# A change to a kernel

A Trainium2 kernel in raw Bass. Each change is traced through the code before it is run; then its result is given, and at the end why.

## The inputs

From the reference program:

~~~python
kernel_name = 'mk_conv_preact_d2_conv_nchw64_3ab5a7'
_drawn_inputs = setup_inputs
def setup_inputs(seed: int = 0):
    np.random.seed(seed)
    _w = jnp.asarray
    def _rec_inputs():
        import jax
        import jax.numpy as jnp
        _gk = jax.random.key(seed)
        x = -0.0002091 + 1 * jax.random.normal(jax.random.fold_in(_gk, 1), (32, 64, 112, 112), jnp.float32)
        return x
    x = _rec_inputs()
    def _L0_conv_setup():
        import jax, jax.numpy as jnp
        import numpy as np
        STRIDE = 1
        PADDING = 1
        key = jax.random.key(seed)
        k1, k2 = jax.random.split(key)
        inp = jax.random.normal(k1, (32, 64, 112, 112), dtype=jnp.float32)
        fan_out = 64 * 3 * 3
        weight = jax.random.normal(k2, (64, 64, 3, 3), dtype=jnp.float32) * jnp.sqrt(2.0 / fan_out)
        alpha = jnp.ones((64, 1, 1, 1), dtype=jnp.float32)
        return {'input': inp, 'weight': weight, 'alpha': alpha}
    _L0_conv_all = _L0_conv_setup()
    _L0_conv_in = {k: v for k, v in _L0_conv_all.items() if k in ('weight', 'alpha', )}
    del _L0_conv_all
    def _L1_conv_setup():
        import jax, jax.numpy as jnp
        from jax import lax
        import numpy as np
        B, DIM, HF, H, W, P = (4, 64, 128, 256, 256, 8)
        key = jax.random.key(seed)
        k0, k1, k2, k3, k4 = jax.random.split(key, 5)
        C2 = 2 * HF
        x = jax.random.normal(k0, (B, DIM, H, W), dtype=jnp.float32)
        w_in = jax.random.normal(k1, (C2, DIM), dtype=jnp.float32) * 0.05
        w_dw = jax.random.normal(k2, (C2, 1, 3, 3), dtype=jnp.float32) * 0.1
        fft_filt = 1.0 + 0.1 * jax.random.normal(k3, (C2, 1, 1, P, P // 2 + 1), dtype=jnp.float32)
        w_out = jax.random.normal(k4, (DIM, HF), dtype=jnp.float32) * 0.05
        return {'x': x, 'w_in': w_in, 'w_dw': w_dw, 'fft_filt': fft_filt, 'w_out': w_out}
    _L1_conv_all = _L1_conv_setup()
    _L1_conv_in = {k: v for k, v in _L1_conv_all.items() if k in ('w_in', 'w_dw', 'fft_filt', 'w_out', )}
    del _L1_conv_all
    return {
        "x": x,
        "L0_conv_weight": _L0_conv_in["weight"],
        "L0_conv_alpha": _L0_conv_in["alpha"],
        "L1_conv_w_in": _L1_conv_in["w_in"],
        "L1_conv_w_dw": _L1_conv_in["w_dw"],
        "L1_conv_fft_filt": _L1_conv_in["fft_filt"],
        "L1_conv_w_out": _L1_conv_in["w_out"],
    }
def setup_inputs(seed=0):
    import zlib
    import numpy as np
    out = dict(_drawn_inputs(seed))
    spreads = {'L0_conv_alpha': (1.0, 0.2)}
    factors = {'L1_conv_w_in': 8.0, 'L1_conv_w_dw': 8.0, 'L1_conv_fft_filt': 8.0, 'L1_conv_w_out': 8.0}
    for name, (base, spread) in spreads.items():
        noise = np.random.default_rng([zlib.crc32(name.encode()), seed]).standard_normal(out[name].shape)
        drawn = base * np.exp(spread * noise) if base else spread * noise
        out[name] = jnp.asarray(drawn.astype(out[name].dtype))
    for name, factor in factors.items():
        out[name] = (out[name] * factor).astype(out[name].dtype)
    return out
~~~

## The kernel

This version passes the check below. Parts that the changes do not touch are left out, as marked.

~~~python
import numpy as np
import concourse.bass as bass
from concourse import mybir
from contextlib import ExitStack
F32 = mybir.dt.float32
F16 = mybir.dt.float16
ACT = mybir.ActivationFunctionType
ALU = mybir.AluOpType
AX = mybir.AxisListType
P = 8
C = 64
C2 = 256
HC = 128
ROWS = P
BW = 2 * P
BPX = P * BW
GN_EPS = 1e-5
RING_STRIPS = 4
ALL_TAPS = [(dy, dx) for dy in (-1, 0, 1) for dx in (-1, 0, 1)]
PE_TAPS = [[(0, 0), (0, -1), (0, 1), (-1, 0)], [(0, 0), (0, -1), (0, 1)]]
DVE_TAPS = [[tap for tap in ALL_TAPS if tap not in taps] for taps in PE_TAPS]
def patch_basis():
    r, s = np.meshgrid(np.arange(P), np.arange(P), indexing="ij")
    columns, picks = [], []
    for k2 in range(P // 2 + 1):
        edge = k2 in (0, P // 2)
        for k1 in range(P // 2 + 1 if edge else P):
            angle = 2 * np.pi * (k1 * r + k2 * s) / P
            mirror = (-k1) % P if edge else k1
            for wave in (np.cos(angle), np.sin(angle)):
                norm = np.sqrt((wave ** 2).sum())
# ... lines 32 to 50 left out
def build(nc, x, conv_w, alpha, w_in, w_dw, filt, w_out, forward, inverse, pick, pair, identity, out):
    B, _, H, W = x.shape
    STRIPS = H // ROWS
    NBLK = W // BW
    NPX = ROWS * W
    TILE = NPX // 2
    HALF_ROWS = ROWS // 2
    PITCH = W + 2
    RING = RING_STRIPS * ROWS
    NF = P * (P // 2 + 1)
    IMG = H * W
# ... lines 62 to 64 left out
    with ctx:
        def sb(name, shape, dt=F32):
            return ctx.enter_context(nc.sbuf_tensor(name, shape, dt))
        def sem(name):
            return ctx.enter_context(nc.semaphore(name))
# ... lines 70 to 86 left out
        csign = sb("csign", [128, 4, 3, 128], F16)
        mult = sb("mult", [BPX, C2])
        N_PE = max(len(k) for k in PE_TAPS)
        diag_hi = sb("diag_hi", [HC, 2, N_PE, HC], F16)
        diag_lo = sb("diag_lo", [HC, 2, N_PE, HC], F16)
        X = sb("X", [128, H, W])
        S = sb("S", [128, H + 2, PITCH], F16)
# ... lines 94 to 117 left out
        h16 = sb("h16", [HC, 2, 2, RING, PITCH], F16)
        gel = sb("gel", [HC, NPX])
        g = sb("g", [HC, NPX])
        o = sb("o", [128, 2, NPX])
        PS = ctx.enter_context(nc.psum_tensor("PS", [128, 8, 512], F32))
        bank = [PS[:, i, :] for i in range(8)]
        def banks(a, n):
            return PS[:, a:a + 2, :].rearrange("p a b -> p (a b)")[:, 0:n]
        dma_const = sem("dma_const")
        dma_conv = sem("dma_conv")
        dma_x = [sem(f"dma_x{part}") for part in range(3)]
        dma_out = [sem("dma_out0"), sem("dma_out1")]
        pool_zero = sem("pool_zero")
        pool_lo = sem("pool_lo")
        pool_rstdx = sem("pool_rstdx")
        pool_rstd1 = sem("pool_rstd1")
        pool_xf = sem("pool_xf")
        pool_h = sem("pool_h")
        pool_g = sem("pool_g")
        pool_o = sem("pool_o")
        dve_prep = sem("dve_prep")
        dve_csign = sem("dve_csign")
# ... lines 140 to 149 left out
        pe_dwB = sem("pe_dwB")
        pe_out = sem("pe_out")
        act_sum = sem("act_sum")
        act_statx = sem("act_statx")
# ... lines 154 to 159 left out
        act_gel = sem("act_gel")
        act_g = sem("act_g")
        act_o = sem("act_o")
        dve_statx = sem("dve_statx")
        dve_conv = sem("dve_conv")
        dve_bn = sem("dve_bn")
        dve_stat1 = sem("dve_stat1")
        dve_tap = sem("dve_tap")
        dve_hf = sem("dve_hf")
        N_CONST = 11
        BACK, DW, OUT = 1, 3, 4
        def spread_over(counts):
            steps, j = {}, 0
            for t, n in counts:
                steps[t] = list(range(j, j + n))
                j += n
            assert j == STRIPS
            return steps
        SUM_STEPS = spread_over([(1, 5), (2, 5), (3, 4)])
        SQ_STEPS = spread_over([(4, 5), (5, 5), (6, 4)])
        NORM_STEPS = spread_over([(8, 4), (9, 3), (10, 3), (11, 3), (12, 1)])
        CONV_STEPS = spread_over([(9, 3), (10, 3), (11, 3), (12, 3), (13, 2)])
        MEAN_STEP, VAR_STEP = 4, 7
        LOADS = [(0, 0, 11), (2, 11, 13), (3, 13, 14)]
        CONV_BANK = [0, 1, 7]
        HF_AFTER = 3
        def item(b, t, lag, prev, front):
            if t >= lag:
                return (b, t - lag, 0) if front else None
            return (b - 1, t - lag + STRIPS, 1) if prev else None
        def tap_pieces(s, dy):
            rows = [i for i in range(ROWS) if 0 <= s * ROWS + i + dy < H]
            if len(rows) == ROWS:
                return [(0, ROWS)]
            return [(rows[0], HALF_ROWS), (HALF_ROWS, rows[-1] + 1)]
        TAP_OPS = [[sum(len(tap_pieces(s, dy)) for dy, _ in DVE_TAPS[half]) for half in range(2)]
                   for s in range(STRIPS)]
        TAPS_IMG = sum(map(sum, TAP_OPS))
        def tap_base(s, half):
            return sum(map(sum, TAP_OPS[:s])) + (TAP_OPS[s][0] if half else 0)
        def slot(parity, s):
            return (parity * STRIPS + s) % RING_STRIPS
        block = ctx.enter_context(nc.Block())
        @block.sync
        def _(sp):
            def load_x(b, parity, part):
                rows = slice(LOADS[part][1] * ROWS, LOADS[part][2] * ROWS)
                sp.dma_start(X[parity * C:(parity + 1) * C, rows, :].rearrange("p a b -> p (a b)"),
                             x[b, :, rows, :].rearrange("c a b -> c (a b)")).then_inc(dma_x[part], 16)
            for dst, src in ((c_fwd, forward), (c_inv, inverse), (c_pick, pick), (c_pair, pair), (c_id, identity),
# ... lines 210 to 219 left out
            sp.dma_start(alpha_sb[C:128], alpha).then_inc(dma_conv, 16)
            def image(b, parity, prev, front, more):
                for t in range(STRIPS if front else OUT):
                    if strip := item(b, t, OUT, prev, front):
                        bb, w, back = strip
                        side = slice((parity + back) % 2 * C, ((parity + back) % 2 + 1) * C)
                        sp.wait_ge(pool_o, bb * STRIPS + w + 1)
                        sp.dma_start(out[bb, :, w * ROWS:(w + 1) * ROWS, :].rearrange("c a b -> c (a b)"),
                                     o[side, w % 2, :]).then_inc(dma_out[w % 2], 16)
                    if more and t == 0:
                        sp.wait_ge(act_sum, b * 2 * STRIPS + STRIPS)
                    for part, (step, _, _) in enumerate(LOADS):
                        if more and t == step:
                            load_x(b + 1, 1 - parity, part)
            image(0, 0, False, True, True)
# ... lines 235 to 240 left out
            sp.wait_ge(dma_out[1], B * 16 * (STRIPS // 2))
        @block.gpsimd
        def _(pool):
            nc.gpsimd.memset(S[:], 0.0).then_inc(pool_zero, 1)
            nc.gpsimd.memset(csign[:], 0.0).then_inc(pool_zero, 1)
            nc.gpsimd.memset(statx[:], 0.0).then_inc(pool_zero, 1)
            nc.gpsimd.memset(mv[:], 0.0).then_inc(pool_zero, 1)
            nc.gpsimd.memset(spread[:], 0.0).then_inc(pool_zero, 1)
            nc.gpsimd.memset(xn[:], 0.0).then_inc(pool_zero, 1)
            nc.gpsimd.memset(m_half[:], -0.5).then_inc(pool_zero, 1)
            nc.gpsimd.memset(h[:], 0.0).then_inc(pool_zero, 1)
            nc.gpsimd.memset(h16[:], 0.0).then_inc(pool_zero, 1)
            pool.wait_ge(pool_zero, 9)
            def rstd_x(b):
                pool.wait_ge(dve_statx, b * 4 + 3)
                nc.gpsimd.tensor_tensor(rstdx[:], vex[:], m_half[:], ALU.pow).then_inc(pool_rstdx, 1)
            def rstd_1(b):
                pool.wait_ge(dve_stat1, b * 6 + 5)
                nc.gpsimd.tensor_tensor(rstd1[:], ve1[:], m_half[:], ALU.pow).then_inc(pool_rstd1, 1)
            def low_part(b, parity, j):
                side = slice(parity * C, (parity + 1) * C)
                pool.wait_ge(act_hi, b * STRIPS + j + 1)
                rows = S[side, 1 + j * ROWS:1 + (j + 1) * ROWS, 1:1 + W]
                nc.gpsimd.tensor_tensor(rows, n32[side, j % N32_BUFS], rows, ALU.subtract).then_inc(pool_lo, 1)
            def image(b, parity, prev, front, more):
                for t in range(STRIPS if front else OUT):
                    strip = item(b, t, BACK, prev, front)
                    out_strip = item(b, t, OUT, prev, front)
                    if out_strip:
                        wb, w, back = out_strip
                        if more and t - 1 in NORM_STEPS:
                            pool.wait_ge(pool_lo, (b + 1) * STRIPS + NORM_STEPS[t - 1][-1] + 1)
                        elif front and t == 0:
                            pool.wait_ge(pool_lo, b * STRIPS + STRIPS)
                        if w or prev:
                            pool.wait_ge(pool_o, wb * STRIPS + w)
                        pool.wait_ge(act_g, wb * STRIPS + w + 1)
                        nc.gpsimd.tensor_tensor(g[:], g[:], gel[:], ALU.mult).then_inc(pool_g, 1)
                    if front and t == 0:
                        pool.wait_ge(pool_lo, b * STRIPS + STRIPS)
                        rstd_1(b)
                        pool.wait_ge(pool_rstd1, b + 1)
                    if front:
                        if out_strip:
                            pool.wait_ge(pool_g, wb * STRIPS + w + 1)
                        elif strip:
                            pool.wait_ge(pool_h, 2 * (b * STRIPS + t - 1))
                        if more and t - 1 in NORM_STEPS:
                            pool.wait_ge(pool_lo, (b + 1) * STRIPS + NORM_STEPS[t - 1][-1] + 1)
                        if more and t - 1 == VAR_STEP:
                            pool.wait_ge(pool_rstdx, b + 2)
                        pool.wait_ge(act_xf, b * STRIPS + t + 1)
                        nc.gpsimd.tensor_tensor(xf[C:128], xf32[C:128], xf[C:128], ALU.subtract).then_inc(pool_xf, 1)
                        pool.wait_ge(pool_xf, b * STRIPS + t + 1)
                    if strip:
                        bb, i, h_back = strip
                        row = slot((parity + h_back) % 2, i) * ROWS
                        for half in range(2):
                            pool.wait_ge(act_h16, 2 * (bb * STRIPS + i) + half + 1)
                            nc.gpsimd.tensor_tensor(h16[:, 1, half, row:row + ROWS, 1:1 + W],
                                                    h[:, half, 1 + row:1 + row + ROWS, 1:1 + W],
                                                    h16[:, 0, half, row:row + ROWS, 1:1 + W],
                                                    ALU.subtract).then_inc(pool_h, 1)
                    if out_strip:
                        side = slice((parity + back) % 2 * C, ((parity + back) % 2 + 1) * C)
                        if strip:
                            pool.wait_ge(pool_h, 2 * (strip[0] * STRIPS + strip[1]) + 2)
                        elif not front:
                            pool.wait_ge(pool_g, wb * STRIPS + w + 1)
                        pool.wait_ge(act_o, wb * STRIPS + w + 1)
                        nc.gpsimd.tensor_tensor(o[side, w % 2, :], o[side, w % 2, :],
                                                X[side, w * ROWS:(w + 1) * ROWS, :].rearrange("p r c -> p (r c)"),
                                                ALU.add).then_inc(pool_o, 1)
                    if more and t == VAR_STEP:
                        pool.wait_ge(pool_o, wb * STRIPS + w + 1)
                        rstd_x(b + 1)
                    if more and t in NORM_STEPS:
                        if not out_strip:
                            pool.wait_ge(pool_h, 2 * (b * STRIPS + t))
                        for j in NORM_STEPS[t]:
                            low_part(b + 1, 1 - parity, j)
            rstd_x(0)
            pool.wait_ge(pool_rstdx, 1)
            for j in range(STRIPS):
                low_part(0, 0, j)
            image(0, 0, False, True, True)
            with pool.Fori(0, (B - 2) // 2) as pair_of:
                image(pool.snap(pair_of * 2 + 1), 1, True, True, True)
                image(pool.snap(pair_of * 2 + 2), 0, True, True, True)
            image(B - 1, 1, True, True, False)
            image(B, 0, True, False, False)
        @block.scalar
        def _(act):
            def junk_free(n):
                if not isinstance(n, int) or n >= 2:
                    act.wait_ge(act_sum, n - 1)
            def sum_strip(b, parity, j):
                side = slice(parity * C, (parity + 1) * C)
                for part, (_, first, _) in enumerate(LOADS):
                    if j == first:
                        act.wait_ge(dma_x[part], b * 16 + 16)
                junk_free(b * 2 * STRIPS + j)
                nc.scalar.activation(junk[j % 2 * C:(j % 2 + 1) * C], X[side, j * ROWS:(j + 1) * ROWS, :].rearrange("p a b -> p (a b)"),
                                     ACT.Copy, accum_out=sums[side, 0, j:j + 1]).then_inc(act_sum, 1)
            def square_strip(b, parity, j):
                side = slice(parity * C, (parity + 1) * C)
                if j == 0:
                    act.wait_ge(act_statx, b * 2 + 1)
                junk_free(b * 2 * STRIPS + STRIPS + j)
                nc.scalar.activation(junk[j % 2 * C:(j % 2 + 1) * C], X[side, j * ROWS:(j + 1) * ROWS, :].rearrange("p a b -> p (a b)"),
                                     ACT.Square, bias=ngmx[side], accum_out=sums[side, 1, j:j + 1]).then_inc(act_sum, 1)
            def mean_to_sbuf(b):
                act.wait_ge(pe_statx, b * 2 + 1)
                nc.scalar.mul(ngmx[:], bank[6][:, 0:1], -1.0 / IMG).then_inc(act_statx, 1)
            def variance_to_sbuf(b):
                act.wait_ge(pe_statx, b * 2 + 2)
                nc.scalar.mul(varx[:], bank[6][:, 0:1], 1.0 / IMG).then_inc(act_statx, 1)
            def normalise_strip(b, parity, j):
                side, other = (slice(q * C, (q + 1) * C) for q in (parity, 1 - parity))
                if j == 0:
                    act.wait_ge(dve_statx, b * 4 + 4)
                if j >= N32_BUFS:
                    act.wait_ge(pool_lo, b * STRIPS + j - N32_BUFS + 1)
                src = X[side, j * ROWS:(j + 1) * ROWS, :]
                for dst in (n32[side, j % N32_BUFS], S[other, 1 + j * ROWS:1 + (j + 1) * ROWS, 1:1 + W],
                            S[side, 1 + j * ROWS:1 + (j + 1) * ROWS, 1:1 + W]):
                    last = nc.scalar.activation(dst, src, ACT.Identity, bias=nbx[side], scale=rstdx[side])
                last.then_inc(act_hi, 1)
            def image(b, parity, prev, front, more):
                side = slice(parity * C, (parity + 1) * C)
                def normalise_x1(m):
                    if m == 0:
                        act.wait_ge(dve_stat1, b * 6 + 6)
                    if prev or m:
                        act.wait_ge(pe_xT, b * STRIPS + m)
                    nc.scalar.activation(xn[0:C].rearrange("p k r c -> p r k c"),
                                         X[side, m * ROWS:(m + 1) * ROWS, :].rearrange("p r (k c) -> p r k c", c=BW),
                                         ACT.Identity, bias=nb1[side], scale=rstd1[side]).then_inc(act_xn, 1)
                for t in range(STRIPS if front else OUT):
                    back_strip = item(b, t, BACK, prev, front)
                    out_strip = item(b, t, OUT, prev, front)
                    if out_strip:
                        wb, w, out_back = out_strip
                        act.wait_ge(dve_tap, wb * TAPS_IMG + tap_base(w, 1) + TAP_OPS[w][1])
                        if w or prev:
                            act.wait_ge(pe_out, wb * STRIPS + w)
                        nc.scalar.activation(g[:].rearrange("p (a b) -> p a b", a=2), PS[:, 2:4, 0:TILE],
                                             ACT.Copy).then_inc(act_g, 1)
                    if front and t == 0:
                        normalise_x1(0)
                    if back_strip:
                        bb, i, back = back_strip
                        at = slot((parity + back) % 2, i)
                        row = at * ROWS
                        for half in range(2):
                            if half == 0:
                                if i >= 3:
                                    act.wait_ge(dve_tap, bb * TAPS_IMG + tap_base(i - 2, 0))
                                elif back or prev:
                                    act.wait_ge(dve_tap, (bb - 1) * TAPS_IMG + tap_base(i + STRIPS - 2, 0))
                            act.wait_ge(pe_h, 2 * (bb * STRIPS + i) + half + 1)
                            src = banks(4 + 2 * half, NBLK * BPX).rearrange("p (k r c) -> p k r c", k=NBLK, r=ROWS)
                            if at == 0:
                                nc.scalar.activation(h[:, half, RING + 1, 1:1 + W].rearrange("p (k c) -> p k c", c=BW),
                                                     src[:, :, 0, :], ACT.Copy)
                            if at == RING_STRIPS - 1:
                                nc.scalar.activation(h[:, half, 0, 1:1 + W].rearrange("p (k c) -> p k c", c=BW),
                                                     src[:, :, ROWS - 1, :], ACT.Copy)
                            nc.scalar.activation(
                                h[:, half, 1 + row:1 + row + ROWS, 1:1 + W].rearrange("p r (k c) -> p k r c", c=BW),
                                src, ACT.Copy).then_inc(act_h, 1)
                    dw = item(b, t, DW, prev, front)
                    def gated():
                        bb, s, _ = dw
                        act.wait_ge(dve_tap, bb * TAPS_IMG + tap_base(s, 1))
                        if s or prev:
                            act.wait_ge(pool_g, bb * STRIPS + s)
                        nc.scalar.activation(gel[:].rearrange("p (a b) -> p a b", a=2), PS[:, 0:2, 0:TILE],
                                             ACT.Gelu).then_inc(act_gel, 1)
                    if front:
                        n = t
                        act.wait_ge(pe_xT, b * STRIPS + n + 1)
                        if n or prev:
                            act.wait_ge(pe_xf, b * STRIPS + n)
                        nc.scalar.activation(xT[:], bank[4][:, 0:NBLK * C].rearrange("p (k c) -> p k c", c=C).unsqueeze(2)
                                             .broadcast_to([BPX, NBLK, 2, C]), ACT.Copy).then_inc(act_xT, 1)
                        if more and t == MEAN_STEP:
                            mean_to_sbuf(b + 1)
                        if more and t == VAR_STEP:
                            variance_to_sbuf(b + 1)
                    if dw:
                        gated()
                    if front:
                        act.wait_ge(pe_xf, b * STRIPS + n + 1)
                        if n or prev:
                            act.wait_ge(pe_hf, 2 * (b * STRIPS + n))
                        spectrum = banks(6, NBLK * BPX).rearrange("p (k f) -> p k f", k=NBLK)
                        nc.scalar.activation(xf32[C:128], spectrum[C:128], ACT.Copy)
                        nc.scalar.activation(xf[:], spectrum, ACT.Copy).then_inc(act_xf, 1)
                    if out_strip:
                        side_out = slice((parity + out_back) % 2 * C, ((parity + out_back) % 2 + 1) * C)
                        act.wait_ge(pe_out, wb * STRIPS + w + 1)
                        if w >= 2 or prev:
                            act.wait_ge(dma_out[w % 2], 16 * (wb * (STRIPS // 2) + w // 2))
                        for q in range(2):
                            last = nc.scalar.activation(o[side_out, w % 2, q * TILE:(q + 1) * TILE],
                                                        bank[5][q * C:(q + 1) * C, 0:TILE], ACT.Copy)
                        last.then_inc(act_o, 1)
                    if back_strip:
                        bb, i, back = back_strip
                        for half in range(2):
                            act.wait_ge(act_h, 2 * (bb * STRIPS + i) + half + 1)
                            nc.scalar.activation(h16[:, 0, half, row:row + ROWS, 1:1 + W],
                                                 h[:, half, 1 + row:1 + row + ROWS, 1:1 + W],
                                                 ACT.Copy).then_inc(act_h16, 1)
                    if front and n + 1 < STRIPS:
                        normalise_x1(n + 1)
                    if more:
                        for j in SUM_STEPS.get(t, ()):
                            sum_strip(b + 1, 1 - parity, j)
                        for j in SQ_STEPS.get(t, ()):
                            square_strip(b + 1, 1 - parity, j)
                        for j in NORM_STEPS.get(t, ()):
                            normalise_strip(b + 1, 1 - parity, j)
            for j in range(STRIPS):
                sum_strip(0, 0, j)
            mean_to_sbuf(0)
            for j in range(STRIPS):
                square_strip(0, 0, j)
            variance_to_sbuf(0)
            act.wait_ge(pool_zero, 9)
            for j in range(STRIPS):
                normalise_strip(0, 0, j)
            image(0, 0, False, True, True)
            with act.Fori(0, (B - 2) // 2) as pair_of:
                image(act.snap(pair_of * 2 + 1), 1, True, True, True)
                image(act.snap(pair_of * 2 + 2), 0, True, True, True)
            image(B - 1, 1, True, True, False)
            image(B, 0, True, False, False)
        @block.vector
        def _(dve):
            dve.wait_ge(dma_conv, 48)
            nc.vector.tensor_scalar(cge[:], craw[:], 0.0, 2.0, ALU.is_ge, ALU.mult).then_inc(dve_sq, 1)
            dve.wait_ge(dve_sq, 1)
            dve.wait_ge(pool_zero, 9)
            for d in range(4):
                for odd in range(2):
                    ky = d - odd
# ... lines 489 to 499 left out
            for half in range(2):
                for k, (dy, dx) in enumerate(PE_TAPS[half]):
                    at = (dy + 1) * 3 + dx + 1
                    nc.vector.tensor_scalar(diag_hi[:, half, k, :], c_id[:], wdw_hi[:, half, at:at + 1], None, ALU.mult)
                    nc.vector.tensor_scalar(diag_lo[:, half, k, :], c_id[:], wdw_lo[:, half, at:at + 1], None,
                                            ALU.mult).then_inc(dve_prep, 1)
            dve.wait_ge(pe_mult, 1)
            nc.vector.tensor_copy(mult[:], bank[5][:, 0:C2]).then_inc(dve_prep, 1)
            def sum_statx(b, parity):
                side = slice(parity * C, (parity + 1) * C)
                dve.wait_ge(act_sum, b * 2 * STRIPS + STRIPS)
                nc.vector.reduce_sum(statx[side, 0:1], sums[side, 0, :], axis=AX.X).then_inc(dve_statx, 1)
            def square_statx(b, parity):
                side = slice(parity * C, (parity + 1) * C)
                dve.wait_ge(act_sum, b * 2 * STRIPS + 2 * STRIPS)
                nc.vector.reduce_sum(statx[side, 1:2], sums[side, 1, :], axis=AX.X).then_inc(dve_statx, 1)
            def scale_statx(b):
                dve.wait_ge(act_statx, b * 2 + 2)
                nc.vector.tensor_scalar(vex[:], varx[:], GN_EPS, None, ALU.add).then_inc(dve_statx, 1)
                dve.wait_ge(pool_rstdx, b + 1)
                nc.vector.tensor_tensor(nbx[:], ngmx[:], rstdx[:], ALU.mult).then_inc(dve_statx, 1)
            def taps(bb, parity, s, half, which):
                base = bb * TAPS_IMG + tap_base(s, half)
                k = 0
                for n, (dy, dx) in enumerate(DVE_TAPS[half]):
                    at = (dy + 1) * 3 + dx + 1
                    for i0, i1 in tap_pieces(s, dy):
                        k += 1
                        if n not in which:
                            continue
                        if k > 1:
                            dve.wait_ge(dve_tap, base + k - 1)
                        elif half == 0:
                            dve.wait_ge(pe_dwA, bb * STRIPS + s + 1)
                        else:
                            dve.wait_ge(pe_dwB, bb * STRIPS + s + 1)
                        if dy == 1 and s + 1 < STRIPS and DVE_TAPS[half][n - 1][0] != 1:
# ... lines 537 to 539 left out
                        if i1 - i0 == ROWS:
                            acc = PS[:, 2 * half:2 * half + 2, 0:TILE].rearrange("p a (r c) -> p a r c", c=W)
                            src = src.rearrange("p (a r) c -> p a r c", a=2)
                        else:
                            q = i0 // HALF_ROWS
                            acc = bank[2 * half + q][:, (i0 - q * HALF_ROWS) * W:(i1 - q * HALF_ROWS) * W]
                            acc = acc.rearrange("p (r c) -> p r c", c=W)
                        nc.vector.scalar_tensor_tensor(out=acc, in0=src, scalar=wdw_sb[:, half, at:at + 1], in1=acc,
                                                       op0=ALU.mult, op1=ALU.add).then_inc(dve_tap, 1)
            def convolved(b, parity, strips):
                side = slice(parity * C, (parity + 1) * C)
                def evacuate(pos, j):
                    dve.wait_ge(pe_conv, b * STRIPS + j + 1)
                    for odd in range(2):
                        rows = slice(j * ROWS + odd, (j + 1) * ROWS, 2)
                        nc.vector.scalar_tensor_tensor(
                            out=X[side, rows, :],
                            in0=bank[CONV_BANK[pos % 3]][odd * C:(odd + 1) * C, 0:TILE].rearrange("p (r c) -> p r c", c=W),
                            scalar=alpha_sb[odd * C:(odd + 1) * C], in1=X[side, rows, :],
                            op0=ALU.mult, op1=ALU.add).then_inc(dve_conv, 1)
                def statistics(j):
                    dve.wait_ge(dve_conv, 2 * (b * STRIPS + j) + 2)
                    for k in range(2):
                        row0 = j * ROWS + k * HALF_ROWS
                        nc.vector.bn_stats(bn[side, 2 * j + k, :],
                                           X[side, row0:row0 + HALF_ROWS, :].rearrange("p a b -> p (a b)")).then_inc(dve_bn, 1)
                for first in range(0, len(strips), 3):
                    for pos in range(first, min(first + 2, len(strips))):
                        evacuate(pos, strips[pos])
                    for pos in range(first, min(first + 3, len(strips))):
                        if pos == first + 2:
                            evacuate(pos, strips[pos])
                        statistics(strips[pos])
# ... lines 573 to 577 left out
            def group_variance(b):
                dve.wait_ge(pe_stat1, b * 2 + 1)
                nc.vector.tensor_tensor(dev[:], mv[:, 0:1], bank[2][:, 0:1], ALU.subtract).then_inc(dve_stat1, 1)
                nc.vector.tensor_copy(gm1[:], bank[2][:, 0:1]).then_inc(dve_stat1, 1)
                dve.wait_ge(dve_stat1, b * 6 + 3)
                nc.vector.scalar_tensor_tensor(out=spread[:], in0=dev[:], scalar=dev[:], in1=mv[:, 1:2],
                                               op0=ALU.mult, op1=ALU.add).then_inc(dve_stat1, 1)
            def image(b, parity, prev, front, more):
                side = slice(parity * C, (parity + 1) * C)
                for t in range(STRIPS if front else OUT):
                    dw = item(b, t, DW, prev, front)
                    back_strip = item(b, t, BACK, prev, front)
                    if dw:
                        bb, s, back = dw
                        par = (parity + back) % 2
                        taps(bb, par, s, 0, range(0, 1))
                    if more and t == MEAN_STEP:
                        sum_statx(b + 1, 1 - parity)
                    if more and t == VAR_STEP:
                        square_statx(b + 1, 1 - parity)
                    if more and t == VAR_STEP + 1:
                        scale_statx(b + 1)
                    if t == 0 and front:
                        group_variance(b)
                    if dw and t == 0 and front:
                        taps(bb, par, s, 0, range(1, HF_AFTER))
                    if t == 0 and front:
                        dve.wait_ge(pe_stat1, b * 2 + 2)
                        nc.vector.tensor_scalar(ve1[:], bank[3][:, 0:1], GN_EPS, None, ALU.add).then_inc(dve_stat1, 1)
                    if dw and not (t == 0 and front):
                        taps(bb, par, s, 0, range(1, HF_AFTER))
                    if back_strip:
                        fb, i, _ = back_strip
                        if i or back_strip[2] or prev:
                            dve.wait_ge(pe_h, 2 * (fb * STRIPS + i))
                        for part, (at, k0, k1) in enumerate(((6, 0, 4), (4, 4, NBLK))):
                            dve.wait_ge(pe_hf, 2 * (fb * STRIPS + i) + part + 1)
                            nc.vector.tensor_tensor(
                                hf[:, k0:k1, :], banks(at, (k1 - k0) * C2).rearrange("p (k c) -> p k c", c=C2),
                                mult[:].unsqueeze(1).broadcast_to([BPX, k1 - k0, C2]), ALU.mult).then_inc(dve_hf, 1)
                    if t == 0 and front:
                        dve.wait_ge(pool_rstd1, b + 1)
                        nc.vector.scalar_tensor_tensor(out=nb1[:], in0=gm1[:], scalar=-1.0, in1=rstd1[:],
                                                       op0=ALU.mult, op1=ALU.mult).then_inc(dve_stat1, 1)
                    if dw:
                        taps(bb, par, s, 0, range(HF_AFTER, 9))
                        taps(bb, par, s, 1, range(9))
                    if more and t in CONV_STEPS:
                        convolved(b + 1, 1 - parity, CONV_STEPS[t])
            sum_statx(0, 0)
# ... lines 628 to 637 left out
        def _(pe):
            def mean_x(b):
                pe.wait_ge(dve_statx, b * 4 + 1)
                nc.tensor.matmul(bank[6][:, 0:1], c_pair[:], statx[:, 0:1], start=True, stop=True).then_inc(pe_statx, 1)
            def variance_x(b):
                pe.wait_ge(dve_statx, b * 4 + 2)
                nc.tensor.matmul(bank[6][:, 0:1], c_pair[:], statx[:, 1:2], start=True, stop=True).then_inc(pe_statx, 1)
            def convolution(b, strips, banks01=None, bank7=None):
                for pos, j in enumerate(strips):
                    pe.wait_ge(pool_lo, b * STRIPS + min(j + 2, STRIPS))
                    if pos >= 3:
                        pe.wait_ge(dve_conv, 2 * (b * STRIPS + j - 2))
# ... lines 650 to 653 left out
                    for d in range(4):
                        for kx in range(3):
                            row0 = j * ROWS + d
                            last = nc.tensor.matmul(bank[CONV_BANK[pos % 3]][:, 0:TILE], csign[:, d, kx, :],
                                                    S[:, row0:row0 + ROWS - 1:2, kx:kx + W],
                                                    start=(d == 0 and kx == 0), stop=(d == 3 and kx == 2))
# ... lines 660 to 686 left out
            pe.wait_ge(dve_prep, sum(map(len, PE_TAPS)) + 2)
            def image(b, parity, prev, front, more):
                for t in range(STRIPS if front else OUT):
                    back_strip = item(b, t, BACK, prev, front)
# ... lines 691 to 698 left out
                    if dw:
                        bb, s, back = dw
                        pe.wait_ge(pool_h, 2 * (bb * STRIPS + s) + 2)
                        if conv_done[0] is not None:
                            pe.wait_ge(dve_conv, conv_done[0])
                        if s or prev:
                            pe.wait_ge(act_gel, bb * STRIPS + s)
                        depthwise((parity + back) % 2, s, 0).then_inc(pe_dwA, 1)
                    if t == 0 and front:
                        pe.wait_ge(dve_stat1, b * 6 + 1)
                        if prev:
                            pe.wait_ge(act_g, bb * STRIPS + s)
                        nc.tensor.matmul(bank[2][:, 0:1], c_pair[:], mv[:, 0:1], start=True, stop=True).then_inc(pe_stat1, 1)
                    if back_strip:
# ... lines 713 to 729 left out
                    if dw:
                        bb, s, back = dw
                        if s or prev:
                            pe.wait_ge(act_g, bb * STRIPS + s)
                        depthwise((parity + back) % 2, s, 1).then_inc(pe_dwB, 1)
                    if back_strip:
                        bb, i, _ = back_strip
# ... lines 737 to 743 left out
                    def transposed():
                        if back_strip:
                            pe.wait_ge(act_h, 2 * (back_strip[0] * STRIPS + back_strip[1]) + 1)
                        pe.wait_ge(act_xn, b * STRIPS + t + 1)
                        nc.tensor.transpose(bank[4][:, (NBLK - 1) * C:(NBLK + 1) * C],
                                            xn[:, NBLK - 1].rearrange("p r c -> p (r c)"), c_id[:])
                        for k in range(NBLK - 1):
                            last = nc.tensor.transpose(bank[4][:, k * C:(k + 1) * C],
                                                       xn[0:C, k].rearrange("p r c -> p (r c)"), c_id[0:C, 0:C])
                        last.then_inc(pe_xT, 1)
                    if front:
                        transposed()
                    if out_strip:
                        bb, w, _ = out_strip
                        pe.wait_ge(pool_g, bb * STRIPS + w + 1)
                        if back_strip:
                            pe.wait_ge(act_h, 2 * (back_strip[0] * STRIPS + back_strip[1]) + 1)
                        elif w:
                            pe.wait_ge(act_o, bb * STRIPS + w)
                        for q in range(2):
                            last = nc.tensor.matmul(bank[5][q * C:(q + 1) * C, 0:TILE], wout_sb[:],
                                                    g[:, q * TILE:(q + 1) * TILE], start=True, stop=True)
                        last.then_inc(pe_out, 1)
                    if front:
                        if back_strip:
# ... lines 769 to 790 left out
def kernel(x, L0_conv_weight, L0_conv_alpha, L1_conv_w_in, L1_conv_w_dw, L1_conv_fft_filt, L1_conv_w_out):
# ... lines 792 to 806 left out
    aps = {name: nc.dram_tensor(f"in_{name}", a.shape, F32, kind="ExternalInput").ap() for name, a in arrays.items()}
    out = nc.dram_tensor("out_x", arrays["x"].shape, F32, kind="ExternalOutput").ap()
# ... lines 809 to 812 left out
~~~

## The check

Each version is built for the chip and then run in the instruction-level simulator with its race detector on. The run must end, and the outputs must be finite and agree with the reference within bounds. A version can fail by a data race, a semaphore race, a deadlock, NaN or inf, wrong values, a read of memory that it has not written, or a refusal by the build. The simulator fills memory that was never written with NaN and refuses most reads of bytes that still belong to an earlier tile.

## Change 1, to the kernel above

~~~diff
--- before.py
+++ after.py
@@ -182,6 +182,7 @@
         MEAN_STEP, VAR_STEP = 4, 7
         LOADS = [(0, 0, 11), (2, 11, 13), (3, 13, 14)]
         CONV_BANK = [0, 1, 7]
+        AHEAD = 1
         HF_AFTER = 3
         def item(b, t, lag, prev, front):
             if t >= lag:
@@ -266,24 +267,17 @@
                 for t in range(STRIPS if front else OUT):
                     strip = item(b, t, BACK, prev, front)
                     out_strip = item(b, t, OUT, prev, front)
-                    if out_strip:
-                        wb, w, back = out_strip
-                        if more and t - 1 in NORM_STEPS:
-                            pool.wait_ge(pool_lo, (b + 1) * STRIPS + NORM_STEPS[t - 1][-1] + 1)
-                        elif front and t == 0:
-                            pool.wait_ge(pool_lo, b * STRIPS + STRIPS)
-                        if w or prev:
-                            pool.wait_ge(pool_o, wb * STRIPS + w)
-                        pool.wait_ge(act_g, wb * STRIPS + w + 1)
-                        nc.gpsimd.tensor_tensor(g[:], g[:], gel[:], ALU.mult).then_inc(pool_g, 1)
+                    dw = item(b, t, DW, prev, front)
                     if front and t == 0:
+                        if prev:
+                            pool.wait_ge(pool_g, b * STRIPS - DW)
                         pool.wait_ge(pool_lo, b * STRIPS + STRIPS)
                         rstd_1(b)
                         pool.wait_ge(pool_rstd1, b + 1)
-                    if front:
-                        if out_strip:
-                            pool.wait_ge(pool_g, wb * STRIPS + w + 1)
-                        elif strip:
+                    elif front:
+                        if t > DW or prev:
+                            pool.wait_ge(pool_g, b * STRIPS + t - DW)
+                        elif t > BACK:
                             pool.wait_ge(pool_h, 2 * (b * STRIPS + t - 1))
                         if more and t - 1 in NORM_STEPS:
                             pool.wait_ge(pool_lo, (b + 1) * STRIPS + NORM_STEPS[t - 1][-1] + 1)
@@ -302,21 +296,28 @@
                                                     h16[:, 0, half, row:row + ROWS, 1:1 + W],
                                                     ALU.subtract).then_inc(pool_h, 1)
                     if out_strip:
+                        wb, w, back = out_strip
                         side = slice((parity + back) % 2 * C, ((parity + back) % 2 + 1) * C)
                         if strip:
                             pool.wait_ge(pool_h, 2 * (strip[0] * STRIPS + strip[1]) + 2)
-                        elif not front:
+                        else:
                             pool.wait_ge(pool_g, wb * STRIPS + w + 1)
                         pool.wait_ge(act_o, wb * STRIPS + w + 1)
                         nc.gpsimd.tensor_tensor(o[side, w % 2, :], o[side, w % 2, :],
                                                 X[side, w * ROWS:(w + 1) * ROWS, :].rearrange("p r c -> p (r c)"),
                                                 ALU.add).then_inc(pool_o, 1)
+                    if dw:
+                        bb, s, _ = dw
+                        if out_strip:
+                            pool.wait_ge(pool_o, wb * STRIPS + w + 1)
+                        pool.wait_ge(act_g, bb * STRIPS + s + 1)
+                        nc.gpsimd.tensor_tensor(g[:], g[:], gel[:], ALU.mult).then_inc(pool_g, 1)
                     if more and t == VAR_STEP:
-                        pool.wait_ge(pool_o, wb * STRIPS + w + 1)
                         rstd_x(b + 1)
                     if more and t in NORM_STEPS:
-                        if not out_strip:
-                            pool.wait_ge(pool_h, 2 * (b * STRIPS + t))
+                        pool.wait_ge(pool_g, bb * STRIPS + s + 1)
+                        if t == VAR_STEP:
+                            pool.wait_ge(pool_rstdx, b + 2)
                         for j in NORM_STEPS[t]:
                             low_part(b + 1, 1 - parity, j)
             rstd_x(0)
@@ -379,13 +380,6 @@
                 for t in range(STRIPS if front else OUT):
                     back_strip = item(b, t, BACK, prev, front)
                     out_strip = item(b, t, OUT, prev, front)
-                    if out_strip:
-                        wb, w, out_back = out_strip
-                        act.wait_ge(dve_tap, wb * TAPS_IMG + tap_base(w, 1) + TAP_OPS[w][1])
-                        if w or prev:
-                            act.wait_ge(pe_out, wb * STRIPS + w)
-                        nc.scalar.activation(g[:].rearrange("p (a b) -> p a b", a=2), PS[:, 2:4, 0:TILE],
-                                             ACT.Copy).then_inc(act_g, 1)
                     if front and t == 0:
                         normalise_x1(0)
                     if back_strip:
@@ -438,6 +432,7 @@
                         nc.scalar.activation(xf32[C:128], spectrum[C:128], ACT.Copy)
                         nc.scalar.activation(xf[:], spectrum, ACT.Copy).then_inc(act_xf, 1)
                     if out_strip:
+                        wb, w, out_back = out_strip
                         side_out = slice((parity + out_back) % 2 * C, ((parity + out_back) % 2 + 1) * C)
                         act.wait_ge(pe_out, wb * STRIPS + w + 1)
                         if w >= 2 or prev:
@@ -455,13 +450,24 @@
                                                  ACT.Copy).then_inc(act_h16, 1)
                     if front and n + 1 < STRIPS:
                         normalise_x1(n + 1)
+                    def for_next_image(first, end):
+                        for j in SUM_STEPS.get(t, [])[first:end]:
+                            sum_strip(b + 1, 1 - parity, j)
+                        for j in SQ_STEPS.get(t, [])[first:end]:
+                            square_strip(b + 1, 1 - parity, j)
+                        for j in NORM_STEPS.get(t, [])[first:end]:
+                            normalise_strip(b + 1, 1 - parity, j)
                     if more:
-                        for j in SUM_STEPS.get(t, ()):
-                            sum_strip(b + 1, 1 - parity, j)
-                        for j in SQ_STEPS.get(t, ()):
-                            square_strip(b + 1, 1 - parity, j)
-                        for j in NORM_STEPS.get(t, ()):
-                            normalise_strip(b + 1, 1 - parity, j)
+                        for_next_image(0, AHEAD)
+                    if dw:
+                        bb, s, _ = dw
+                        act.wait_ge(dve_tap, bb * TAPS_IMG + tap_base(s, 1) + TAP_OPS[s][1])
+                        if s or prev:
+                            act.wait_ge(pe_out, bb * STRIPS + s)
+                        nc.scalar.activation(g[:].rearrange("p (a b) -> p a b", a=2), PS[:, 2:4, 0:TILE],
+                                             ACT.Copy).then_inc(act_g, 1)
+                    if more:
+                        for_next_image(AHEAD, STRIPS)
             for j in range(STRIPS):
                 sum_strip(0, 0, j)
             mean_to_sbuf(0)
~~~

### Trace

1. The diff in order.
 - `AHEAD = 1` is a new constant.
 - Pool: the `g *= gel` multiply leaves the head of a step, where it served `out_strip`. It moves behind the `o` add, is indexed by `dw`, and its waits go with it (pool_lo, pool_o, act_g).
 - Pool, before `xf`: waits become `pool_g >= b*14 - 3` at t=0, `b*14 + t - 3` later, or pool_h.
 - Pool: the waits around the `o` add, `rstd_x` and `low_part` change.
 - Act: the `g` copy from banks 2 and 3 moves from the head of a step to its end, indexed by `dw`.
 - Act: `wb, w, out_back` is now unpacked at the `o` part.
 - Act: next-image work is split into `[0:1]` before the copy and `[1:14]` after it.

2. Strip numbers. DW=3, OUT=4. The old copy at step t+1 took w=t-3; the new one at step t takes s=t-3, the same strip. Image 0: first copy at t=3, s=0; at t=13, s=10. With prev, t=0,1,2 give strips 11,12,13 of b-1, and t=3 gives strip 0 of b. In `image(B, 0, True, False, False)`, t=0..2 give 11..13 and t=3 gives None. That is 14 copies per image with no gap or repeat.

3. Does the early copy read unfinished banks 2 and 3? `act.wait_ge(dve_tap, bb * TAPS_IMG + tap_base(s, 1) + TAP_OPS[s][1])` covers both halves of strip s. PE's next writers are `depthwise(..., 1)` after `pe.wait_ge(act_g, bb * STRIPS + s)`, which for strip s+1 demands s+1 copies, and the `pe_stat1` matmul at t=0, which demands (b-1)*14+11 copies. Strip 10's copy is number 11, so the bank conflict is closed.

4. Buffer `g`. Before overwriting it for strip s, act waits `pe_out >= bb*14+s`, so PE has read strip s-1; PE had waited pool_g for that strip, so Pool had finished too. Example: image 0, t=4, s=1 needs pe_out 1, produced by PE's out_strip w=0 at t=4, whose `pool_g >= 1` comes from Pool's step 3. At t=3, s=0 and prev is False, so there is no wait and no earlier user. Image B, t=0: pe_out (B-1)*14+11 comes from w=10 at that step, and act has just waited for it in the `o` part.

5. Buffer `gel`. `gated()` waits `pool_g >= bb*14+s`. At step 8, s=5, five multiplies; the fifth is strip 4 in Pool's step 7. The multiply for s follows act_g s+1, and act issues its copy after the Gelu. But does that prove the Gelu finished? Act's queue is strict FIFO, and the act_g increment belongs to a later act instruction. Earlier code had the same two act writers behind a single act_g wait, with fewer instructions between them in some steps; completion of a later act instruction was already the carrier. For strip s the chain also runs through act's `pe_out`/`act_o` or `act_h` waits at most steps. At image 0, t=3 the gel is followed by the xf copies, h16, further activations and then the copy on the same queue, so this ordering is at least as long as before whenever that work exists. The distance is never zero: in image B at t=1 the two `o` activations lie between.

6. Pool counts. At t=0 with prev, `b*14-3` = (b-1)*14+11, reached by the previous image's step 13 (s=10). At t=1, `b*14-2`, which strip 11 gives. Image 0, t=4: pool_g 1, from s=0 at t=3. At t=2 and 3: pool_h 2 and 4, from back strips 0 and 1. None asks for the current step's product.

7. The `o` add without a back strip: image B, t=1, w=11 waits pool_g (B-1)*14+12, given by t=0's s=11. At t=3, w=13 waits 14, from t=2. The loop ends cleanly, and sp's pool_o waits are fed in order.

8. Can act's new end-of-step wait form a cycle? Act step t needs DVE's half-1 taps of step t, which need `pe_dwB` of step t, whose printed wait is for copy s-1, made at step t-1. DVE's own hf wait needs pe_hf of the previous step's strip. `convolved` comes after those taps, so it is not waited on. No loop in the printed lines.

9. Statistics. The sums of steps 1 to 3 (5,5,4) now finish after the step-3 copy; DVE asks for them at step 4. Squares of steps 4 to 6 are asked for at 7. Strip 13's sum waits `dma_x[2]`, issued by sp at t=3 after pool_o of strip 13 of b-1; Pool makes that add before waiting for act_g, and act_o and act_h16 precede the sums. Closed.

10. `rstd_x(b+1)` at Pool step 7 waits for `vex`, made in DVE step 8 after the first tap. That tap needs pe_dwA of step 8: pool_h through strip 5 (Pool step 6) and act_gel 5 (act step 7). Act's step-8 Gelu needs strip 4's multiply, which now precedes `rstd_x`. Pool does not block its own supplier.

11. Normalisation is the delicate part: Pool's `low_part` at step t now follows the multiply at t, hence act's copy at t. `N32_BUFS` is in omitted lines. Step 9: act does j=4 before the copy, needing pool_lo of 5-N32_BUFS strips, at most 4 even for one buffer. Pool delivers four in step 8. Then comes the copy, then j=5,6, whose `low_part` partners are free to run. Step 10 starts with j=7, needing at most 7, and step 9 delivers through 7. Step 12 starts with j=13, needing at most 13, delivered by step 11. `AHEAD = 1` is therefore safe for any buffer count.

12. Convolution: step 9 needs pool_lo up to 4, then 7, 10, 13, 14 for steps 10 to 13; the preceding NORM steps give exactly 4, 7, 10, 13, 14. The exact PE placement is omitted, but each need is met by step t-1.

13. Removed pool_o wait before `rstd_x`: the same count is now waited for before the multiply, which precedes it. The xf at step 8 still waits pool_rstdx. The `if t == VAR_STEP` inside NORM is dead, since 7 is not a key. `bb, s` there are dw's values, because `if dw` reassigns `bb` after `strip`. At image 0, t=3 the multiply follows h16 without a pool_h wait, but shares no bytes with it, and the operands of both start at partition 0.

14. h16 and h ring reuse: act's wait on `tap_base(i - 2, 0)` covers strip i-3 entire, and with it pe_dwB. It is unchanged, and the moved copy makes act's knowledge of taps earlier, not later. `dw` is assigned before both uses, `SUM_STEPS.get(t, [])` slices lists, and no new operand shape or engine appears.

15. Weighing: no fault was found. The riskiest new access is act's `g` copy at the end of step t, closed by the `pe_out` and `dve_tap` waits, and the riskiest cycle is closed by the one-strip split. Omitted PE lines leave a small doubt. The forecast is that the version passes.

Verdict before the run: it passes the check (chance of passing: 88 in 100).

### Result

The version deadlocked.

~~~text
DeadlockException: Deadlock detected!
simulate(): machine quiescent with 47 timeline(s) still parked — deadlock:
  core 0 I-11587: parked on SemWait { wait: SyncWait { sync_type: semaphore, id: 124, ant_name: Some("pe_hf"), wait_mode: sem_ge_imm, wait_value: Some(1), wait_reg: None }, receive_overhead_ns: 7 }
  core 0 I-18644: parked on SemWait { wait: SyncWait { sync_type: semaphore, id: 111, ant_name: Some("pool_xf"), wait_mode: sem_ge_imm, wait_value: Some(1), wait_reg: None }, receive_overhead_ns: 29 }
~~~

## Trying a fix

The message lists two of 47 parked timelines. `pe_hf` 1 is DVE's wait for strip 0's first half, `2 * (fb * STRIPS + i) + part + 1`. `pool_xf` 1 is likely PE's, in a left-out line before that transform. The change turned `if front:` into `elif front:` behind `if front and t == 0:`, and the unchanged lines below it, the `xf` subtraction included, became part of the `elif`. Pool therefore skips `xf` at t=0 and at t=1 waits for `act_xf` 2. Act's second spectrum copy needs `pe_hf` 2, PE needs `pool_xf` 1, and only Pool raises it: a ring. The repair must run that body at every front step, after `rstd_1` at t=0. A separate `if front:` does so without duplicating the body; no other printed branch has this slip.

~~~diff
--- before.py
+++ after.py
@@ -275,5 +275,5 @@
                         rstd_1(b)
                         pool.wait_ge(pool_rstd1, b + 1)
-                    elif front:
+                    if front:
                         if t > DW or prev:
                             pool.wait_ge(pool_g, b * STRIPS + t - DW)
~~~

Pool again makes one `xf` per front step, so `pool_xf` reaches 1 at step 0 and stays level with its `b * STRIPS + t + 1` waits. At t=0 with prev, the repeated `pool_g` wait asks for the same `b * 14 - 3`; without prev neither branch waits. The moved copy and multiply were never reached in the failed run, so a hidden race or ring through left-out PE lines remains possible, but the printed counts close. Chance of passing: 88 in 100.

The patched version passed the check.

The pass confirms that a separate `if front:` cures the fault and uncovers no second one in the check; the patched version was not run on a chip. That PE is the one waiting on `pool_xf` rests on left-out lines. The patch gives up nothing of the change. At t=0 with `prev` it repeats a `pool_g` wait already met. The dead `if t == VAR_STEP:` inside the `NORM_STEPS` branch stays and could be removed.

## Why change 1 failed

The deciding rule comes from the code and the message: an increment that is never issued cannot meet a wait. Before the change, a separate `if front:` held the subtraction and its increment, so they ran at t=0 as at every other front step. The Trainium skill's page on debugging hangs lists unsatisfiable semaphore waits as a cause, so a chip would hang too (not run).

The trace in hindsight. The values in step 6 hold, but what it took from them does not. It checked the values for t=0 with prev and for t=1 as though both led on to the `xf` subtraction. It assumed that the `elif front:` swap altered only the waits and never asked which branch owned the context lines below it. Step 1 had the same reading: "Pool, before `xf`: waits become". It also let the `pool_lo` wait go with the multiply, but in its new place only `pool_o` and `act_g` waits stand before it. Running Pool by hand for image 0, t=0 would have shown `rstd_1(b)`, the `pool_rstd1` wait, and then nothing for `act_xf` or `pool_xf`. Over an image, 13 increments stand against 14 strips.

Step 8 looked for a cycle only around act's moved copy, and step 15's "no fault was found" fell with step 6.

Step 5 counted act's `pe_out` and `act_h` waits as part of the chain behind the Gelu of strip s. They wait for work that does not depend on that Gelu, so the `act_g` wait rests on act's queue order alone. Its comparison with the earlier code was also backwards. The old copy came at the head of the next step, after all the next-image work, while the new one comes after at most one strip of each kind of it. The distance from the Gelu is therefore the same or shorter, never longer. The patched version keeps the same single `act_g` wait and passed, so this is a gap in the argument, not the reported fault.

Step 13 was right that `if t == VAR_STEP` is dead.

To carry over. When a diff turns an `if` into an `elif`, or merges two branches, list the unchanged lines that hang under the new branch and run the first trip by hand, counting each semaphore's increments against the waits for them.
